# A change to a kernel

A Trainium2 kernel in raw Bass. Each change is traced through the code before it is run; then its result is given, and at the end why.

## The inputs

From the reference program:

~~~python
kernel_name = 'mk_adj_resnorm_d4_adj_r2_ac0af1'
~~~

The reference program's inputs, by name, type and shape:

~~~text
x: float32 [16, 512, 256]
adj: float32 [512, 512]
L0_gnn_weight: float32 [256, 256]
L0_gnn_bias: float32 [256]
L1_gnn_w_qkv: float32 [256, 768]
L1_gnn_w_proj: float32 [256, 256]
L1_gnn_b_proj: float32 [256]
L1_gnn_ln_gamma: float32 [256]
L1_gnn_ln_beta: float32 [256]
L2_gnn_w3_w: float32 [256, 512]
L2_gnn_w3_b: float32 [256]
L2_gnn_u3_w: float32 [256, 256]
L2_gnn_u3_b: float32 [256]
L2_gnn_w4_w: float32 [256, 512]
L2_gnn_w4_b: float32 [256]
L2_gnn_w5_w: float32 [256, 512]
L2_gnn_w5_b: float32 [256]
L2_gnn_u5_w: float32 [256, 256]
L2_gnn_u5_b: float32 [256]
L3_gnn_Wq: float32 [256, 256]
L3_gnn_bq: float32 [256]
L3_gnn_Wk: float32 [256, 256]
L3_gnn_bk: float32 [256]
L3_gnn_Wv: float32 [256, 256]
L3_gnn_bv: float32 [256]
L3_gnn_Wo: float32 [256, 256]
L3_gnn_bo: float32 [256]
~~~

## The kernel

This version passes the check below. Parts that the changes do not touch are left out, as marked.

~~~python
from collections import namedtuple
from contextlib import ExitStack
import concourse.bass as bass
from concourse import mybir
F32 = mybir.dt.float32
F32R = mybir.dt.float32r
BF16 = mybir.dt.bfloat16
ALU = mybir.AluOpType
ACT = mybir.ActivationFunctionType
AX_X = mybir.AxisListType.X
P = 128
BANKS = 8
STREAMS = 3
# ... lines 14 to 16 left out
GRU_STEPS = 3
AHEAD = 3
P_RING = 3
PT_RING = 8
STACKED = 3
SPARE = 8
SHIFTS = 2
SUMS_RING = 2
HI, LO = 0, 1
WARM = 17
PARTS = 2
class Signal:
    def __init__(self, sem, steps):
        self.sem, self.steps, self.next = sem, list(steps), 0
        self.place = {step: i for i, step in enumerate(self.steps)}
    def at(self, step, it=0):
        return it * len(self.steps) + self.place[step] + 1
    def all(self, steps):
        return max(self.at(step) for step in steps)
    def raised_by(self, instruction, step):
        assert self.steps[self.next % len(self.steps)] == step, (self.sem, self.steps[self.next % len(self.steps)], step)
        instruction.then_inc(self.sem, 1)
        self.next += 1
TILE_US = {"scores": 0.31, "stt": 0.61, "exp": 0.71, "transpose": 0.36, "recip": 0.12, "rsum": 0.62}
# ... lines 41 to 45 left out
DVE_US = {"scale": 0.4, "w0": 1.66, "mom_o": 0.88, "norm_o": 2.52, "rows2": 1.14, "h": 2.06, "res2": 1.55, "proj3": 1.55,
          "out1": 0.34, "b0": 1.25}
POOL_US = {"scale": 2.35, "beta": 2.35, "bo": 2.35, "out3": 0.7}
# ... lines 49 to 63 stand in the diff
    kind, what = key[:2]
    if kind == "raw":
        return RAW_US[what]
    if kind == "prep":
        return (PREP_US.get(key[2], 0.6) if key[2] not in TURNED or key[1] == "DVE" else 0.6), 0.2
    if kind == "load" and what < STREAMS:
        return FIRST_US
    if kind in TILE_US:
# ... lines 72 to 115 left out
    kind, what = key[:2]
    if kind == "prep":
        return f"prep {key[2]}"
    if kind in ("pe", "act", "dve", "pool"):
        b = key[2]
        if what in FIRST and b < STREAMS and (what not in ("q", "k", "v") or key[3] == 1) and (
                what != "rstd" or key[3] == "n0"):
# ... lines 123 to 126 left out
    if kind in ("scores", "stt", "sum", "st", "exp", "mask") and what < FIRST_TILES:
# ... lines 128 to 130 left out
def took(piece, engine=None):
# ... lines 132 to 134 left out
        self.queues, self.by_engine, self.banks = {}, {}, {}
    def add(self, queue, engines, key, *after, opens=(), frees=(), takes=None):
        engines = (engines,) if isinstance(engines, str) else engines
        us, late = nominal(key)
        us = us if takes is None else takes
        self.queues.setdefault(queue, []).append(Piece(key, engines, us, late, after, opens, frees))
    def ways(self):
        pieces, then, waits = {}, {}, {}
# ... lines 143 to 149 left out
        for key in line:
# ... lines 151 to 155 left out
        for key in reversed(line):
# ... lines 157 to 164 left out
        self.by_engine = {}
# ... lines 166 to 202 left out
def adj_resnorm_kernel(nc, x, adj, w0, b0, wqkv, wproj, bproj, gamma, beta, w3, w3b, u3, u3b, w4, w4b,
                       w5, w5b, u5, u5b, wq, bq, wk, bk, wv, bv, wo, bo, out):
    B, N, D = x.shape
    H = 8
    HD = D // H
    NT = N // P
    FT = D // P
    HG = P // HD
    G = H // HG
    HALVES = 2
    QH = N // HALVES
    QT = QH // P
    SCALE = float(HD) ** -0.5
    GROUP = HG * QT
    GROUPS = G * HALVES
# ... lines 218 to 222 left out
    STRAIGHT = {unit for unit in UNITS if unit[0] == 3 or unit in STRAIGHT_FIRST}
    unit_at = {unit: i for i, unit in enumerate(UNITS)}
    TILES = len(UNITS) * SIDE
    place_of, users = {}, {}
    turn = 0
    for layer, b, g in UNITS:
# ... lines 229 to 240 left out
    def tile_of(t):
        i, r = divmod(t, SIDE)
        half, r = divmod(r, GROUP)
        h, q = divmod(r, QT)
        return *UNITS[i], half, h, q
    def half_of(grp):
        layer, b, g, half, *_ = tile_of(grp * GROUP)
        return layer, b, g * HALVES + half
    def group_at(layer, b, gh):
        return unit_at[layer, b, gh // HALVES] * HALVES + gh % HALVES
    def straight(t):
        return UNITS[t // SIDE] in STRAIGHT
    def in_rows(t):
        return divmod(t % (HALVES * GROUP), NT)
    def in_columns(t):
        return divmod(t % GROUP, HG)
    def loads_of(layer, b, g, h):
        at = place_of[layer, b, g, h]
# ... lines 259 to 264 left out
        layer, b, g, h = mine[n - 1]
        return ("stt" if (layer, b, g) in STRAIGHT else "exp"), last_of_head(layer, b, g, h)
    def last_of_head(layer, b, g, h):
        after = (unit_at[layer, b, g] + 1) * SIDE
# ... lines 269 to 271 left out
    later_groups = [grp for grp in range(len(UNITS) * HALVES) if straight(grp * GROUP)]
    later_at = {grp: i for i, grp in enumerate(later_groups)}
    order = Order()
    add = order.add
# ... lines 276 to 294 left out
    later = ("o1", "q3", "k3", "v3", "o3")
# ... lines 296 to 304 left out
    for name, ready in zip(turned, (("prep", "DVE", "w3-w4"), ("prep", "DVE", "w4"), ("prep", "DVE", "w5"), ("raw", "gru"),
                                    ("prep", "ACT", "half_u5"))):
        add("turned", "PE", ("prep", "PE", name), ready, opens=[("turn", name)])
        add(("turned", "ACT"), "ACT", ("prep", "ACT", name), ("prep", "PE", name))
        add(("turned", "DVE"), "DVE", ("prep", "DVE", f"lo_{name}"), ("prep", "ACT", name), frees=[("turn", name)])
# ... lines 310 to 318 stand in the diff
        return ("dve", "b0", b) if what == "scale" and b < STREAMS else ("pool", what, b)
    for n, (what, of) in enumerate(ROWS[1:], 1):
        add("rows", "SP", ("row", n), *[added(ROWS[n - 1][0], b) for b in ROWS[n - 1][1]],
            *([("raw", "bo_sum")] if what == "bo" else []))
    for b in bs:
        j = b % STREAMS
        pe, act, dve, pool, sp = ((e, j) for e in ("pe", "act", "dve", "pool", "sp"))
# ... lines 326 to 340 left out
        for tp in range(NT // 2):
            add(pe, "PE", ("pe", "w0", b, tp), ("dve", "ax", b, FT - 1), ("prep", "DVE", "lo_w0"),
                opens=[("w0", b, tp)])
# ... lines 344 to 348 left out
        for layer in (1, 3):
            if layer == 3:
                o_done = ("pool", "out3", group_at(1, b, GROUPS - 1))
                for tp in range(NT // 2):
                    add(pe, "PE", ("pe", "proj1", b, tp), o_done, opens=[("proj1", b, tp)])
                    add(dve, "DVE", ("dve", "proj1", b, tp), ("pe", "proj1", b, tp),
                        frees=[("proj1", b, tp)])
# ... lines 356 to 374 left out
                for s in range(GRU_STEPS):
# ... lines 376 to 395 left out
                    for o in range(FT):
                        add(pe, "PE", ("pe", "c", b, s, o), ("pool", "rh", b, s, FT - 1))
                        add(act, "ACT", ("act", "c", b, s, o), ("pe", "c", b, s, o))
                        add(dve, "DVE", ("dve", "h", b, s, o), ("act", "c", b, s, o), ("act", "zt", b, s, o),
                            frees=[("c", b, s, o)])
# ... lines 401 to 408 left out
                for tp in range(NT // 2):
                    add(dve, "DVE", ("dve", "res2", b, tp), ("pe", "hT", b, GRU_STEPS - 1, tp),
                        frees=[("hT", b, GRU_STEPS - 1, tp)])
# ... lines 412 to 418 left out
            row = "beta" if layer == 1 else "bo"
            add(pool, "POOL", ("pool", row, b), ("dve",) + xT + (FT - 1,), ("row", row_at[row, b]))
            for g in range(G):
                for x_ in "qk":
                    add(pe, "PE", ("pe", x_, b, layer, g), ("dve",) + xT + (FT - 1,), ("prep", "DVE", "lo_qkv1"),
                        opens=[(x_, b, layer, g)])
                    evacuated(b, (x_, b, layer), g)
                for h in range(HG):
# ... lines 427 to 429 left out
                        last = last_in_place(layer, b, g, h)
                        behind = [last] if last else []
# ... lines 432 to 438 stand in the diff
        o_done = [("pool", "out3", group_at(3, b, GROUPS - 2 + tp)) for tp in range(NT // 2)]
        for tp in range(NT // 2):
            add(pe, "PE", ("pe", "proj3", b, tp), o_done[tp], opens=[("proj3", b, tp)])
            add(dve, "DVE", ("dve", "proj3", b, tp), ("pe", "proj3", b, tp), ("pool", "bo", b),
                ("stt", last_of_head(3, b, 1, 1)),
                frees=[("proj3", b, tp)])
# ... lines 445 to 448 left out
    sides = [(b, g, hp) for layer, b, g in UNITS if (layer, b, g) not in STRAIGHT for hp in range(HG // SHIFTS)]
    side_at = {side: i // (HG // SHIFTS) for i, side in enumerate(sides)}
# ... lines 451 to 460 stand in the diff
    first_tiles = [t for t in range(TILES) if not straight(t)]
    later_tiles = [t for t in range(TILES) if straight(t)]
    for n, t in enumerate(first_tiles):
        layer, b, g, *_ = tile_of(t)
        h, q = in_rows(t)
        behind = [("sum", first_tiles[n - AHEAD])] if n >= AHEAD else []
        if h == 0 and q == 0 and side_at[b, g, 0]:
            behind.append(("minT",) + sides[sides.index((b, g, 0)) - 1])
# ... lines 469 to 475 stand in the diff
        layer, b, g, half, h, q = tile_of(t)
        add("scores3", "PE", ("scores", t), ("stack", layer, b, g, h),
            *([("stt", later_tiles[n - AHEAD])] if n >= AHEAD else []), opens=[("scores", t)])
    for t in range(TILES):
        layer, b, g, half, *_ = tile_of(t)
        grp = t // GROUP
        last = ("values", grp - 1, PARTS - 1)
# ... lines 483 to 489 stand in the diff
            if row % GROUP == GROUP - 1:
                hp = row // GROUP
# ... lines 492 to 500 left out
            add("exp1", "ACT", ("exp", t), ("st", t), takes=FIRST_LAYER_US["exp"])
            add("mask", "DVE", ("mask", t), ("exp", t), *held, frees=[("st", t)])
# ... lines 503 to 513 stand in the diff
            add("stt3", "DVE", ("stt", t), ("scores", t), *([("transpose", older)] if older is not None else []),
                frees=[("scores", t)])
            two_back = later_at[grp] - 2
# ... lines 517 to 520 left out
            if t % GROUP == GROUP - 1:
# ... lines 522 to 525 left out
                for part in range(PARTS):
                    done = part == PARTS - 1
                    add("values", "PE", ("values", grp, part), *(() if part else tail),
# ... lines 529 to 536 stand in the diff
    col, at = {}, 0
    for name in ("w0", "q1", "k1", "v1", "o1", "q3", "k3", "v3", "o3", "w3", "w4", "w5", "u3", "u5"):
        col[name] = at
# ... lines 540 to 544 left out
    with ExitStack() as ctx:
        def sb(name, shape, dt=F32):
            return ctx.enter_context(nc.sbuf_tensor(name, shape, dt))
        def sem(name):
            return ctx.enter_context(nc.semaphore(name))
# ... lines 550 to 552 left out
        mask1 = sb("mask1", [P, NT, N], BF16)
        mask3 = sb("mask3", [P, NT, N])
        rows = sb("rows", [P, 3, D])
        before_ident = sb("before_ident", [P, HG * NT + P])
        row_least, ident = before_ident[:, 0:HG * NT], before_ident[:, HG * NT:HG * NT + P]
# ... lines 558 to 562 left out
            return few[:, taken - n:taken]
        cols = of_few(5 * FT).rearrange("p (i f) -> p i f", i=5)
        dinv, power, least, one, spare = (of_few(n) for n in (NT, NT, P_RING, 1, SPARE))
# ... lines 566 to 575 stand in the diff
            qk.append(sb(f"qk{j}", [P, 2, 2, FT * N], F32R))
            qk32.append(nc.alloc_sbuf_tensor_at(f"qk32_{j}", [P, 2, 2, FT * N], F32, offset=base))
            gate.append(nc.alloc_sbuf_tensor_at(f"gate{j}", [P, 2, FT, N], F32, offset=base))
# ... lines 579 to 581 left out
        stats = [qk32[j][:, 1, 0, 0:6 * NT].rearrange("p (t c) -> p t c", t=NT) for j in js]
        at = nc.sbuf_base
        stack = sb("stack", [P, 2, HG, N], F32R)
# ... lines 585 to 591 stand in the diff
        pt_v = PT[:, :, :].rearrange("p r (k q) -> p r k q", k=NT)
        v_v = [vh[j][:, :].rearrange("p (t d) -> p t d", t=NT) for j in js]
# ... lines 594 to 605 left out
        bo_sum = nc.dram_tensor("bo_sum", [1, D], F32, kind="Internal").ap()
# ... lines 607 to 612 left out
        full = [Signal(sem(f"bank{i}_full"), order.on_bank[i]) for i in range(BANKS)]
        x_loaded = [sem(f"x_loaded{j}") for j in js]
        stacked = {at: sem("stacked_" + "_".join(map(str, at))) for at in users}
        ones_stacked = [sem(f"ones_stacked{j}") for j in js]
        stored = [sem(f"stored{j}") for j in js]
        adj_loaded, w0_loaded, rows_loaded, qkv1_loaded, gru_loaded, rest_loaded, small_loaded = (
            sem(f"{name}_loaded") for name in ("adj", "w0", "rows", "qkv1", "gru", "rest", "small"))
# ... lines 620 to 627 stand in the diff
        dve_mark = sem("dve_mark")
        steps_h = [f"h{s}{i}" for s in range(GRU_STEPS - 1) for i in range(2)]
        nat_steps = [f"x{t}" for t in range(NT)] + ["rows2"] + steps_h
# ... lines 631 to 644 left out
        def signals(name, steps):
            return [Signal(sem(f"{name}{j}"), steps) for j in js]
# ... lines 647 to 651 left out
        out_lo = signals("out_lo", [f"o{n}{g}" for n in (1, 3) for g in range(GROUPS)])
        qk_hi = signals("qk_hi", qk_steps[1] + a_steps + qk_steps[3])
        qk_lo = signals("qk_lo", qk_steps[1] + a_steps + qk_steps[3])
        v_ready = signals("v_ready", [f"v{n}{tp}" for n in (1, 3) for tp in range(NT // 2)])
# ... lines 656 to 673 left out
        groups = range(len(UNITS) * HALVES)
        shifted1 = Signal(sem("shifted1"), first_tiles)
        shifted3 = Signal(sem("shifted3"), later_tiles)
        exped1 = Signal(sem("exped1"), first_tiles)
        exped3 = Signal(sem("exped3"), later_tiles)
        moved = {e: [key[1] for key in order.by_engine[e] if key[0] == "pt"] for e in ("ACT", "DVE")}
        pt_act = Signal(sem("pt_act"), moved["ACT"])
# ... lines 681 to 687 stand in the diff
        neg_lo = Signal(sem("neg_lo"), sides)
# ... lines 689 to 695 stand in the diff
                sig = shifted3 if straight(b) else first_summed
# ... lines 697 to 702 stand in the diff
                sig = pt_act if order.engine_of["pt", b] == "ACT" else pt_dve
                return sig, sig.at(b)
# ... lines 705 to 723 left out
            else:
                of, step = {"a": (qk_lo, "a"), "z": (gate_z, "z"), "c": (new_h, "h"),
# ... lines 726 to 728 left out
        def place(*name):
            return bank[order.banks[name]]
        def wait_free(pe, *name):
            uses = order.on_bank[order.banks[name]]
            n = uses.index(name)
            if n and uses[n - 1] != ("warm", 0):
                sig, value = last_read(*uses[n - 1])
                pe.wait_ge(sig.sem, value)
        def fill(instruction, *name):
            full[order.banks[name]].raised_by(instruction, name)
# ... lines 739 to 742 left out
        def wait_full(eng, *name):
            bank_full = full[order.banks[name]]
            eng.wait_ge(bank_full.sem, bank_full.at(name))
        def wait_sig(eng, sig, step, b):
            eng.wait_ge(sig.sem, sig.at(step, b // STREAMS))
# ... lines 748 to 751 left out
                    eng.wait_ge(sig.sem, sig.at(last))
        def least_at(h, q):
# ... lines 754 to 765 stand in the diff
        def pt_slots(grp, h):
            at = (grp * GROUP + h * QT) % PT_RING
# ... lines 768 to 770 left out
        plain = {"w0": slice(0, col["q1"]), "qkv1": slice(col["q1"], col["o1"]),
                 **{name: slice(col[name], col[name] + D) for name in later}}
        @block.sync
        def _(sp):
            def weights(names, loaded):
                for name, w in names:
                    c = col[name]
                    sp.dma_start(raw[:, :, c:c + w.shape[1]], w.rearrange("(k p) c -> p k c", p=P)).then_inc(loaded, 16)
            def small(to, vectors, loaded):
# ... lines 780 to 782 left out
            def raw_loads(what):
                if what == "adj":
                    sp.dma_start(adj_n, adj.rearrange("(t p) m -> p t m", p=P)).then_inc(adj_loaded, 16)
# ... lines 786 to 800 left out
                    sp.wait_ge(prep_dve.sem, prep_dve.at("bo"))
# ... lines 802 to 806 left out
            for key in order.by_engine["SP"]:
# ... lines 808 to 824 left out
                elif key[0] == "load":
                    b = key[1]
                    if b >= STREAMS:
                        for h in range(HG):
                            at, loads = loads_of(3, b - STREAMS, 1, h)
                            sp.wait_ge(stacked[at], loads)
# ... lines 831 to 833 left out
                    else:
                        sp.dma_start(res[b][:, :, :], x_v[b]).then_inc(x_loaded[b], 16)
                elif key[0] == "store":
                    b = key[1]
                    wait_sig(sp, norm_ready[b % STREAMS], f"n3{NT - 1}", b)
                    sp.dma_start(out_v[b], res[b % STREAMS][:, :, :]).then_inc(stored[b % STREAMS], 16)
                elif key[0] == "negrow":
                    b, g, hp = key[1:]
                    sp.wait_ge(neg_lo.sem, neg_lo.at((b, g, hp)))
                    if side_at[b, g, hp]:
                        sp.wait_ge(shift_row[hp], side_at[b, g, hp] * 16 * 2 * SHIFTS)
                    for s in (HI, LO):
                        r = STACKED * HD + s
                        for h in range(hp * SHIFTS, (hp + 1) * SHIFTS):
# ... lines 848 to 856 stand in the diff
                    sp.dma_start(qk[j][rs, :, 1, 0:N].bitcast(F32), stack[rs, 1, 0:2, :].bitcast(F32)).then_inc(ones_stacked[j], 16)
                else:
                    _, layer, b, g, h = key
                    j = b % STREAMS
                    wait_sig(sp, qk_lo[j], f"k{layer}{g}", b)
                    if layer == 1 and b < 2 and g == 0:
                        sp.wait_ge(prep_dve.sem, len(prep_dve.steps))
                        sp.wait_ge(prep_pool.sem, len(prep_pool.steps))
                        sp.wait_ge(bo_stored, 16)
                    at = place_of[layer, b, g, h]
                    last = last_in_place(layer, b, g, h)
                    if at[0] == "own":
                        for i in range(HG):
                            of, loads = loads_of(layer, b, 0, i)
                            sp.wait_ge(stacked[of], loads)
                    elif last and last[0] == "exp":
                        sp.wait_ge(exped1.sem, exped1.at(last[1]))
                    elif last:
                        sp.wait_ge(shifted3.sem, shifted3.at(last[1]))
                    rs = slice(h * HD, (h + 1) * HD)
                    both = qk[j][rs, :, :, g * N:(g + 1) * N].bitcast(F32)
                    to = (qk[j][:, h, :, 0:N] if at[0] == "own" else stack[:, :, at[1], :]).bitcast(F32)
                    flat = both.rearrange("p i s n -> p (i s) n")
                    for c, parts in enumerate((flat[:, 0:4:3, :], flat[:, 0:3:2, :], flat[:, 1:3, :])):
                        sp.dma_start(to[c * HD:(c + 1) * HD], parts).then_inc(stacked[at], 16)
            for j in js:
                sp.wait_ge(stored[j], len(bs[j::STREAMS]) * 16)
        @block.gpsimd
        def _(pool):
# ... lines 886 to 891 stand in the diff
            prep_pool.raised_by(k, "ident")
            def bias_columns():
# ... lines 894 to 898 left out
                pool.wait_ge(prep_pool.sem, prep_pool.at("r"))
                prep_pool.raised_by(pool.tensor_scalar(cols[:, 2:4, :], cols[:, 2:4, :], 0.5, None, ALU.mult), "half")
            def powers():
                pool.wait_ge(prep_dve.sem, prep_dve.at("some"))
# ... lines 903 to 929 left out
            def output_lo(grp):
                layer, b, gh = half_of(grp)
# ... lines 932 to 955 left out
                gru_lo[j].raised_by(i, f"{step}{s}{f}")
            def sums_of(grp):
# ... lines 958 to 967 stand in the diff
                rsum_ready.raised_by(i, grp)
            for key in order.by_engine["POOL"]:
                if key[0] == "prep" and key[2] == "pow":
# ... lines 971 to 976 stand in the diff
                    rstds(*key[2:])
                elif key[1] == "oadd":
# ... lines 979 to 988 left out
        def _(act):
# ... lines 990 to 1031 left out
            def exp(t):
                layer, b, g, half, h, q = tile_of(t)
                grp = t // GROUP
                if not straight(t):
                    wait_full(act, "st", t)
# ... lines 1037 to 1040 left out
                if t % GROUP == 0 and later_at[grp] >= 2:
                    act.wait_ge(rsum_ready.sem, rsum_ready.at(later_groups[later_at[grp] - 2]))
                p = probs[:, t % P_RING, :]
                k = act.activation(p, p, ACT.Exp, bias=least[:, t % P_RING:t % P_RING + 1], scale=-1.0,
                                   accum_out=sums[:, later_at[grp] % 2, q * HG + h:q * HG + h + 1])
                exped3.raised_by(k, t)
            def sum_row(t):
# ... lines 1048 to 1061 stand in the diff
                if t >= PT_RING and not pe_has_passed(("values", (t - PT_RING) // GROUP, PARTS - 1), by=("transpose", t)):
                    wait_full(act, "values", (t - PT_RING) // GROUP)
                k = act.activation(PT[:, t % PT_RING, :], place("transpose", t)[:, :], ACT.Copy)
                pt_act.raised_by(k, t)
            def shift_hi(b, g, hp):
                wait_full(act, "minT", b, g, hp)
# ... lines 1068 to 1073 stand in the diff
                rb_ready.raised_by(k, grp)
            def output_hi(grp):
                layer, b, gh = half_of(grp)
# ... lines 1077 to 1080 left out
            def scale(b, t):
                j = b % STREAMS
                act.wait_ge(x_loaded[j], b // STREAMS * 16 * 2 + 16)
                if b < STREAMS and t == 0:
                    act.wait_ge(prep_dve.sem, prep_dve.at("dinv"))
# ... lines 1086 to 1142 left out
            for key in order.by_engine["ACT"]:
# ... lines 1144 to 1146 left out
                    exp(key[1])
                elif key[0] == "sum":
# ... lines 1149 to 1154 stand in the diff
                    factors(key[2])
                elif key[1] == "out2":
# ... lines 1157 to 1185 left out
        def _(dve):
            prep = prep_dve.raised_by
            def prepare(what):
                if what == "deg":
                    dve.wait_ge(adj_loaded, 16)
                    prep(dve.tensor_reduce(out=deg[:, 0, :], in_=adj_n, axis=AX_X, op=ALU.add), "sum")
                    dve.wait_ge(prep_dve.sem, prep_dve.at("sum"))
# ... lines 1193 to 1212 left out
                elif what == "w3-w4":
                    dve.wait_ge(prep_dve.sem, prep_dve.at("w4"))
# ... lines 1215 to 1219 left out
                elif what[3:] in turned:
                    name = what[3:]
                    dve.wait_ge(prep_act.sem, prep_act.at(name))
# ... lines 1223 to 1231 stand in the diff
            aparts = [0]
            def apart():
# ... lines 1234 to 1262 left out
            def shift(t):
                layer, b, g, half, h, q = tile_of(t)
# ... lines 1265 to 1275 left out
                else:
# ... lines 1277 to 1279 left out
                    k = dve.tensor_tensor_reduce(
                        out=probs[:, t % P_RING, :], in0=place("scores", t)[:, :],
                        in1=(mask1 if layer == 1 else mask3)[:, half * QT + q, :], scale=1.0, scalar=3.4e38, op0=ALU.add, op1=ALU.min,
                        accum_out=least[:, t % P_RING:t % P_RING + 1])
# ... lines 1284 to 1286 left out
                k = dve.scalar_tensor_tensor(shifts(b, g, hp, LO), place("minT", b, g, hp)[0:SHIFTS * NT, 0:P], -1.0,
                                             shifts(b, g, hp, HI).bitcast(F32), ALU.mult, ALU.subtract)
                neg_lo.raised_by(k, (b, g, hp))
            def only_edges(t):
# ... lines 1291 to 1296 left out
                elif grp:
                    wait_full(dve, "values", grp - 1)
# ... lines 1299 to 1303 left out
            def move_pt(t):
                wait_full(dve, "transpose", t)
                if t >= PT_RING and not pe_has_passed(("values", (t - PT_RING) // GROUP, PARTS - 1), by=("transpose", t)):
                    wait_full(dve, "values", (t - PT_RING) // GROUP)
                k = dve.tensor_copy(PT[:, t % PT_RING, :], place("transpose", t)[:, :])
                pt_dve.raised_by(k, t)
            def reciprocals(grp):
                if grp in later_at:
                    dve.wait_ge(exped3.sem, exped3.at(grp * GROUP + GROUP - 1))
                    k = dve.reciprocal(group_sums(grp), group_sums(grp))
                    recip_ready.raised_by(k, grp)
# ... lines 1315 to 1325 stand in the diff
                wait_sig(dve, *after, b)
                if name[0] == "proj3":
                    wait_sig(dve, biased[j], "bo", b)
# ... lines 1329 to 1355 left out
                    k = dve.scalar_tensor_tensor(res[j][:, t, :], place("w0", b, tp)[:, i * D:(i + 1) * D],
                                                 dinv[:, t:t + 1], x_rows(b, t), ALU.mult, ALU.add)
# ... lines 1358 to 1465 left out
        def _(pe):
# ... lines 1467 to 1471 left out
                        pe.wait_ge(prep_pool.sem, prep_pool.at("ident"))
# ... lines 1473 to 1478 left out
                    pe.wait_ge(prep_pool.sem, prep_pool.at("ident"))
# ... lines 1480 to 1543 left out
            def scores(t):
                layer, b, g, half, h, q = tile_of(t)
                wait_free(pe, "scores", t)
                if not straight(t):
                    h, q = in_rows(t)
                    half = 0
# ... lines 1550 to 1557 left out
            def least_rows(b, g, hp):
                name = ("minT", b, g, hp)
                wait_free(pe, *name)
                pe.wait_ge(shifted1.sem, shifted1.at(unit_at[1, b, g] * SIDE + (hp + 1) * GROUP - 1))
                at = least_at(hp * SHIFTS, 0)
                k = pe.transpose(place(*name)[:, 0:P], before_ident[:, at:at + P], ident)
                fill(k, *name)
            def columns(t):
# ... lines 1566 to 1571 stand in the diff
                        pe.wait_ge(ones_stacked[b % STREAMS], 16 * len([c for c in turned_own if c % STREAMS == b % STREAMS and c <= b]))
                rs = slice(0, STACKED * HD + 2)
                for c in range(2):
# ... lines 1575 to 1578 left out
            def edge_values(grp, part):
                layer, b, g, *_ = tile_of(grp * GROUP)
                j, dst = b % STREAMS, place("values", grp)
                if part == 0:
                    wait_free(pe, "values", grp)
                    if half_of(grp)[2] % HALVES == 0:
                        wait_sig(pe, v_ready[j], f"v{layer}{NT // 2 - 1}", b)
                pe.wait_ge(masked.sem, masked.at(grp * GROUP + (part + 1) * HG - 1))
                for c in range(2):
                    m = 2 * part + c
                    for h in range(HG):
                        at = (g * HG + h) * HD
                        k = pe.matmul(dst[h * HD:(h + 1) * HD, 0:QH], v_v[j][:, m, at:at + HD],
                                      PT[:, part * HG + h, c * QH:(c + 1) * QH], start=(m == 0), stop=(m == NT - 1))
# ... lines 1593 to 1599 stand in the diff
                for q in range(QT):
                    k = pe.transpose(dst[:, QH + q * P:QH + (q + 1) * P], rsum[:, q, :], ident[:, :])
                fill(k, "values", grp)
# ... lines 1603 to 1609 left out
            def values(grp, part):
                layer, b, g, *_ = tile_of(grp * GROUP)
                j, dst = b % STREAMS, place("values", grp)
                if part == 0:
                    wait_free(pe, "values", grp)
                    if half_of(grp)[2] % HALVES == 0:
                        wait_sig(pe, v_ready[j], f"v{layer}{NT // 2 - 1}", b)
                    wait_pt(pe, grp * GROUP + GROUP - 1)
# ... lines 1618 to 1657 left out
            for key in order.by_engine["PE"]:
# ... lines 1659 to 1661 left out
                    scores(key[1])
                elif key[0] == "transpose":
# ... lines 1664 to 1669 stand in the diff
                    edge_values(*key[1:])
                elif key[0] == "values":
                    values(*key[1:])
                elif key[1] == "ax":
# ... lines 1674 to 1677 left out
                    if f == 0 and b < STREAMS:
                        pe.wait_ge(prep_dve.sem, prep_dve.all(adjs))
# ... lines 1680 to 1686 left out
                elif key[1] == "w0":
                    b, tp = key[2:]
                    wait_free(pe, "w0", b, tp)
                    wait_sig(pe, feat_lo[b % STREAMS], f"ax{FT - 1}", b)
                    if b < STREAMS:
                        pe.wait_ge(prep_dve.sem, prep_dve.at("lo_w0"))
# ... lines 1693 to 1706 left out
                        pe.wait_ge(prep_dve.sem, prep_dve.at("lo_qkv1"))
# ... lines 1708 to 1721 left out
def kernel(**inputs):
# ... lines 1723 to 1728 left out
    for name in _INS:
        a = _np.ascontiguousarray(inputs[name])
        arrays[f"in_{name}_dram"] = a
        args.append(nc.dram_tensor(f"in_{name}_dram", a.shape, _mybir.dt.from_np(a.dtype), kind="ExternalInput").ap())
    shape = inputs["x"].shape
    args.append(nc.dram_tensor("out_dram", shape, _mybir.dt.float32, kind="ExternalOutput").ap())
# ... lines 1735 to 1737 left out
~~~

## The check

Each version is built for the chip and then run in the instruction-level simulator with its race detector on. The run must end, and the outputs must be finite and agree with the reference within bounds. A version can fail by a data race, a semaphore race, a deadlock, NaN or inf, wrong values, a read of memory that it has not written, or a refusal by the build. The simulator fills memory that was never written with NaN and refuses most reads of bytes that still belong to an earlier tile. The race detector takes semaphore waits and drains, with what follows from them, as order. Queue order serves between TensorE's matmuls and transposes, except in the row-tile case below; on another engine it does not order a compute instruction's write after an earlier compute instruction's read, whatever the distance. It also counts as data races, when nothing orders them, two engines on one PSUM bank and 32-partition quadrant, reads included; two matmuls from different row tiles of one tiling mode into one bank and quadrant; and two Pool instructions in which different Q7 cores both read or both write the same 16 partitions, the cores being counted from each operand's start partition. A wait on an engine's compute instruction covers its earlier compute instructions. Most reads of SBUF or PSUM bytes last written under another tensor's name are refused, padding included.

## Change 1, to the kernel above

~~~diff
--- before.py
+++ after.py
@@ -49,15 +49,15 @@
 SP_US = {"row": 0.6, "load": 0.6, "store": 0.6, "stack": 1.9}
 LATE = {"scores": 0.13, "stt": 0.11, "exp": 0.05, "transpose": 0.28, "pt": 0.13, "recip": 0.22, "rsum": 0.1, "values": 0.28,
         "pe": 0.2, "act": 0.14, "dve": 0.11, "pool": 0.15, "row": 2.0, "load": 3.5, "store": 3.0, "stack": 2.4}
-LATE |= {"st": 0.13, "mask": 0.11, "sum": 0.05, "minT": 0.28, "neg": 0.14, "neglo": 0.11, "negrow": 2.0, "onerow": 2.0}
-TILE_US |= {"st": 0.24, "mask": 0.61, "sum": 0.67, "minT": 0.16, "neg": 0.22, "neglo": 0.2, "negrow": 2.4, "onerow": 0.6}
+LATE |= {"recT": 0.28, "rec": 0.14, "recout": 2.2, "factor": 2.6, "st": 0.13, "mask": 0.11, "sum": 0.05, "minT": 0.28, "neg": 0.14, "neglo": 0.11, "negrow": 2.0, "onerow": 2.0}
+TILE_US |= {"recT": 0.12, "rec": 0.2, "recout": 0.6, "factor": 2.4, "st": 0.24, "mask": 0.61, "sum": 0.67, "minT": 0.16, "neg": 0.22, "neglo": 0.2, "negrow": 2.4, "onerow": 0.6}
 FIRST_LAYER_US = {"scores": 0.24, "exp": 0.48}
 TO_PE = 0.2
 PREP_US = {"deg": 2.65, "mask1": 1.21, "mask3": 1.6, "warm": 3.6, "w3": 0.7, "w4": 0.7, "w3-w4": 0.7, "w5": 0.7, "dinv": 0.1, "pow": 1.05, "q1": 0.6, "q3": 0.6,
            "cols": 1.6, "bv": 0.6, "bo": 0.4, "hi_qkv1": 1.5, "lo_qkv1": 1.7,
-           "lo_q3": 0.6, "hi_q3": 0.5, "bo_sum": 0.1}
-RAW_US = {"adj": (0.6, 4.9), "w0": (0.6, 6.7), "rows": (1.2, 3.0), "qkv1": (0.6, 8.4), "gru": (4.0, 11.2), "rest": (4.0, 8.7),
-          "small": (6.0, 3.5), "bo_sum": (0.6, 3.0)}
+           "lo_q3": 0.6, "hi_q3": 0.5, "bo_sum": 0.1, "ones": 2.0}
+RAW_US = {"adj": (0.6, 4.9), "w0": (0.6, 6.7), "rows": (1.2, 8.8), "qkv1": (0.6, 8.4), "gru": (4.0, 11.2), "rest": (4.0, 8.7),
+          "small": (6.0, 6.0), "bo_sum": (0.6, 3.0)}
 FIRST_US = (0.6, 7.0)
 TURNED = ("w3", "w4", "w5", "u3", "u5")
 def nominal(key):
@@ -310,9 +310,9 @@
     add("biases_pool", "POOL", ("prep", "POOL", "cols"), ("raw", "small"), ("raw", "rows"))
     add("biases", "PE", ("prep", "PE", "bv"), ("raw", "small"), ("raw", "rest"), opens=[("bv", 0)])
     add("biases", "DVE", ("prep", "DVE", "bo"), ("prep", "PE", "bv"), frees=[("bv", 0)])
-    add("ones", "DVE", ("prep", "DVE", "ones"), ("prep", "DVE", "lo_w0"), ("prep", "DVE", "lo_qkv1"),
+    add("ones", "POOL", ("prep", "POOL", "ones"), ("prep", "DVE", "lo_w0"), ("prep", "DVE", "lo_qkv1"),
         *(("prep", "DVE", f"lo_{name}") for name in later), ("prep", "DVE", "bo"))
-    prepared = [("prep", "DVE", name) for name in ("ones", "lo_w0", "lo_qkv1", *(f"lo_{name}" for name in later), "lo_u5", "mask1",
+    prepared = [("prep", "DVE", name) for name in ("lo_w0", "lo_qkv1", *(f"lo_{name}" for name in later), "lo_u5", "mask1",
                                                      "dinv", adjs[-1])]
     prepared += [("prep", "DVE", "mask3"), ("prep", "POOL", "cols"), ("raw", "bo_sum")]
     def added(what, b):
@@ -432,7 +432,7 @@
                     add(sp, "SP", ("stack", layer, b, g, h), ("dve", "k", b, layer, g),
                         *(prepared if layer == 1 and b < 2 and g == 0 else []), *behind)
                 if layer == 1 and g and (layer, b, g) not in STRAIGHT:
-                    add(sp, "SP", ("onerow", b), *[("stack", layer, b, 0, i) for i in range(HG)])
+                    add(sp, "SP", ("onerow", b), ("prep", "POOL", "ones"), *[("stack", layer, b, 0, i) for i in range(HG)])
             for tp in range(NT // 2):
                 add(pe, "PE", ("pe", "v", b, layer, tp), ("prep", "PE", "w4"), ("prep", "PE", "w5"), opens=[("v", b, layer, tp)])
                 add(act, "ACT", ("act", "v", b, layer, tp), ("pe", "v", b, layer, tp), frees=[("v", b, layer, tp)])
@@ -451,10 +451,7 @@
     turned_own = [b for b in bs if (1, b, 1) not in STRAIGHT]
     def sums_before(b, g):
         n = side_at[b, g, 0] - SUMS_RING
-        if n < 0:
-            return None
-        b, g, hp = sides[n * HG // SHIFTS]
-        return group_at(1, b, g * HALVES)
+        return sides[n * HG // SHIFTS][:2] if n >= 0 else None
     def least_before(t):
         n = first_tiles.index(t) - SIDE
         return first_tiles[n] if n >= 0 else None
@@ -469,7 +466,7 @@
         add("scores1", "PE", ("scores", t), ("stack", 1, b, g, h), *behind, opens=[("scores", t)], takes=FIRST_LAYER_US["scores"])
     for n, t in enumerate(first_tiles):
         layer, b, g, *_ = tile_of(t)
-        add("st", "PE", ("st", t), ("negrow", b, g, in_columns(t)[1] // SHIFTS), *([("onerow", b)] if g else []),
+        add("st", "PE", ("st", t), ("prep", "POOL", "ones"), ("negrow", b, g, in_columns(t)[1] // SHIFTS), *([("onerow", b)] if g else []),
             *([("values", t // GROUP - 1, 0)] if t >= GROUP and t % GROUP else []),
             *([("mask", first_tiles[n - AHEAD])] if n >= AHEAD else []), opens=[("st", t)])
     for n, t in enumerate(later_tiles):
@@ -483,7 +480,7 @@
         if not straight(t):
             row, i = t % (HALVES * GROUP), in_columns(t)[0]
             read = sums_before(b, g)
-            sums_read = [("rsum", read), ("rsum", read + 1)] if read is not None else []
+            sums_read = [("rec", *read)] if read is not None else []
             older = least_before(t)
             add("stt1", "DVE", ("stt", t), ("scores", t), *([("sum", older)] if older is not None else []))
             add("sum1", "ACT", ("sum", t), ("stt", t), *sums_read, frees=[("scores", t)])
@@ -503,11 +500,13 @@
             if t % GROUP == GROUP - 1:
                 if half == 0:
                     add("recip1", "DVE", ("recip", grp), ("sum", grp * GROUP + SIDE - 1))
-                add("rsum", "POOL", ("rsum", grp), ("recip", grp - half),
-                    *([("pool", "out3", grp - 1)] if grp else []))
+                    add("spread", "PE", ("recT", b, g), ("recip", grp), opens=[("recT", b, g)])
+                    add("spread", "ACT", ("rec", b, g), ("recT", b, g), ("act", "v", b, 1, NT // 2 - 1), frees=[("recT", b, g)])
+                    add("spread", "SP", ("recout", b, g), ("rec", b, g))
+                    add("spread", "SP", ("factor", b, g), ("recout", b, g))
                 for part in range(PARTS):
                     add("values", "PE", ("values", grp, part), ("mask", grp * GROUP + (part + 1) * HG - 1),
-                        *([("rsum", grp)] if part else []), ("act", "v", b, layer, NT // 2 - 1),
+                        ("act", "v", b, layer, NT // 2 - 1),
                         opens=() if part else [("values", grp)])
         else:
             older = before_in_ring(t)
@@ -529,8 +528,12 @@
                         *([("rsum", grp)] if done else []), ("act", "v", b, layer, NT // 2 - 1),
                         opens=() if part else [("values", grp)])
         if t % GROUP == GROUP - 1:
-            add("out", "ACT", ("act", "out0", grp), ("values", grp, PARTS - 1))
-            add("out_dve", "DVE", ("dve", "out1", grp), ("act", "out0", grp), frees=[("values", grp)])
+            if straight(t):
+                add("out", "ACT", ("act", "out0", grp), ("values", grp, PARTS - 1))
+                add("out_dve", "DVE", ("dve", "out1", grp), ("act", "out0", grp), frees=[("values", grp)])
+            else:
+                add("out_dve", "DVE", ("dve", "out1", grp), ("values", grp, PARTS - 1), ("factor", b, g),
+                    *([("pool", "out3", grp - 1)] if grp else []), frees=[("values", grp)])
             add("out", "ACT", ("act", "out2", grp), ("dve", "out1", grp))
             add("out_pool", "POOL", ("pool", "out3", grp), ("act", "out2", grp))
     order.run()
@@ -566,10 +569,12 @@
         mv = [of_few(2 * NT).rearrange("p (t c) -> p t c", t=NT) for j in js]
         res = [sb(f"res{j}", [P, NT, D]) for j in js]
         vh = [sb(f"vh{j}", [P, NT * D]) for j in js]
-        feat = []
+        feat, feat32 = [], []
         for j in js:
             feat2_at = nc.sbuf_base
+            feat_at = nc.sbuf_base
             feat.append(sb(f"feat{j}", [P, 2, FT, N], F32R))
+            feat32.append(nc.alloc_sbuf_tensor_at(f"feat32_{j}", [P, 2, FT, N], F32, offset=feat_at))
         qk, gate, qk32 = [], [], []
         for j in js:
             base = nc.sbuf_base
@@ -585,7 +590,7 @@
         PT = sb("PT", [P, PT_RING, NT * P])
         probs = sb("probs", [P, P_RING, N])
         sums = sb("sums", [P, 2, QT * HG])
-        first_sums = sb("first_sums", [P, SUMS_RING, HALVES, QT * HG])
+        first_sums = sb("first_sums", [P, SUMS_RING, HD])
         o32 = sb("o32", [P, QH])
         assert nc.sbuf_top >= nc.sbuf_base, nc.sbuf_base
         rsum = o32[:, :].rearrange("p (q c) -> p q c", q=QT)
@@ -620,8 +625,10 @@
         bo_stored = sem("bo_stored")
         row_loaded = sem("row_loaded")
         parts_of = {"deg": ["sum", "least", "some"], "cols": ["bq", "z", "r", "c", "half"]}
-        prep_pool = Signal(sem("prep_pool"), ["zero", "power", "one", "ident"] + [
-            step for key in order.by_engine["POOL"] if key[0] == "prep" for step in parts_of.get(key[2], [key[2]])])
+        prep_pool = Signal(sem("prep_pool"), ["zero", "power", "one", "sums", "ident"] + [
+            step for key in order.by_engine["POOL"] if key[0] == "prep" and key[2] != "ones"
+            for step in parts_of.get(key[2], [key[2]])])
+        ones_laid = sem("ones_laid")
         prep_dve = Signal(sem("prep_dve"), [step for key in order.by_engine["DVE"] if key[0] == "prep"
                                             for step in parts_of.get(key[2], [key[2]])])
         prep_act = Signal(sem("prep_act"), [key[2] for key in order.by_engine["ACT"] if key[0] == "prep"])
@@ -681,7 +688,7 @@
         pt_dve = Signal(sem("pt_dve"), moved["DVE"])
         recip_ready = Signal(sem("recip_ready"), later_groups)
         first_recip = Signal(sem("first_recip"), [grp for grp in groups if grp not in later_at and grp % HALVES == 0])
-        rsum_ready = Signal(sem("rsum_ready"), groups)
+        rsum_ready = Signal(sem("rsum_ready"), later_groups)
         first_summed = Signal(sem("first_summed"), first_tiles)
         first_groups = [grp for grp in groups if grp not in later_at]
         neg_hi = Signal(sem("neg_hi"), sides)
@@ -689,7 +696,12 @@
         shift_row = [sem(f"shift_row{hp}") for hp in range(HG // SHIFTS)]
         masked = Signal(sem("masked"), first_tiles)
         half_read = Signal(sem("half_read"), first_groups)
-        rb_ready = Signal(sem("rb_ready"), groups)
+        rb_ready = Signal(sem("rb_ready"), later_groups)
+        turned_units = [(b, g) for b, g, hp in sides if hp == 0]
+        rec_moved = Signal(sem("rec_moved"), turned_units)
+        inverse_stored = sem("inverse_stored")
+        factor_laid = sem("factor_laid")
+        inverses = nc.dram_tensor("inverses", [len(turned_units), HG * NT, P], F32, kind="Internal").ap()
         o32_ready = Signal(sem("o32_ready"), groups)
         def last_read(kind, b, *at):
             if kind == "scores":
@@ -697,6 +709,8 @@
                 return sig, sig.at(b)
             if kind == "st":
                 return masked, masked.at(b)
+            if kind == "recT":
+                return rec_moved, rec_moved.at((b, *at))
             if kind == "minT":
                 return neg_lo, neg_lo.at((b, *at))
             if kind == "transpose":
@@ -754,12 +768,13 @@
             return (HG - SHIFTS - h // SHIFTS * SHIFTS + h % SHIFTS) * NT + q
         def shifts(b, g, hp, s):
             at = hp * QH + s * P
-            return feat[b % STREAMS][0:SHIFTS * NT, LO, g, at:at + P]
+            return feat[b % STREAMS][0:SHIFTS * NT, HI, g, at:at + P]
+        def inverse_sums(b, g):
+            return feat32[b % STREAMS][HD:HD + HG * NT, HI, g, 0:P]
+        def unit_sums(b, g):
+            return first_sums[:, side_at[b, g, 0] % SUMS_RING, :]
         def group_sums(grp):
-            layer, b, g, half, *_ = tile_of(grp * GROUP)
-            if grp in later_at:
-                return sums[:, later_at[grp] % 2, :]
-            return first_sums[:, side_at[b, g, 0] % SUMS_RING, half, :]
+            return sums[:, later_at[grp] % 2, :]
         def side(layer, b, g, h, i):
             where, *at = place_of[layer, b, g, h]
             return qk[at[0]][:, at[1], i, 0:N] if where == "own" else stack[:, i, at[0], :]
@@ -848,9 +863,22 @@
                             i = h % SHIFTS * NT
                             sp.dma_start(side(1, b, g, h, 0)[r:r + 1, :].bitcast(F32).rearrange("p (q n) -> p q n", q=NT),
                                          shifts(b, g, hp, s)[i:i + NT, :].bitcast(F32)).then_inc(shift_row[hp], 16)
+                elif key[0] == "recout":
+                    b, g = key[1:]
+                    sp.wait_ge(rec_moved.sem, rec_moved.at((b, g)))
+                    sp.dma_start(inverses[turned_units.index((b, g))], inverse_sums(b, g)).then_inc(inverse_stored, 16)
+                elif key[0] == "factor":
+                    b, g = key[1:]
+                    n = turned_units.index((b, g))
+                    sp.wait_ge(inverse_stored, 16 * (n + 1))
+                    for h in range(HG):
+                        to = feat32[b % STREAMS][h * HD:(h + 1) * HD, LO, g, :]
+                        row = inverses[n, h * NT:(h + 1) * NT, :].rearrange("q n -> (q n)")
+                        sp.dma_start(to, row.partition_broadcast(HD)).then_inc(factor_laid, 16)
                 elif key[0] == "onerow":
                     j = key[1] % STREAMS
                     rs = slice(STACKED * HD, STACKED * HD + 2)
+                    sp.wait_ge(ones_laid, 1)
                     for i in range(HG):
                         of, loads = loads_of(1, key[1], 0, i)
                         sp.wait_ge(stacked[of], loads)
@@ -886,6 +914,7 @@
             prep_pool.raised_by(pool.memset(ident[:, :], 0.0), "zero")
             prep_pool.raised_by(pool.memset(power[:, :], -0.5), "power")
             prep_pool.raised_by(pool.memset(one[:, :], 1.0), "one")
+            prep_pool.raised_by(pool.memset(first_sums[:, :, HG * NT:HD], 0.0), "sums")
             pool.wait_ge(prep_pool.sem, prep_pool.at("one"))
             k = pool.affine_select(out=ident[:, :], in_=ident[:, :], compare_op=ALU.not_equal, fill=1.0, base=0,
                                    pattern=[[-1, P]], channel_multiplier=1)
@@ -958,10 +987,7 @@
                 if grp:
                     layer, b, gh = half_of(grp - 1)
                     wait_sig(pool, out_lo[b % STREAMS], f"o{layer}{gh}", b)
-                if grp in later_at:
-                    pool.wait_ge(recip_ready.sem, recip_ready.at(grp))
-                else:
-                    pool.wait_ge(first_recip.sem, first_recip.at(grp - grp % HALVES))
+                pool.wait_ge(recip_ready.sem, recip_ready.at(grp))
                 i = pool.tensor_tensor(rsum.rearrange("p q (h d) -> p (q h) d", h=HG),
                                        group_sums(grp).unsqueeze(2).broadcast_to([P, QT * HG, HD]),
                                        one[:, :].unsqueeze(2).broadcast_to([P, QT * HG, HD]), ALU.mult)
@@ -971,6 +997,9 @@
                     powers()
                 elif key[0] == "prep" and key[2] == "cols":
                     bias_columns()
+                elif key[0] == "prep":
+                    pool.wait_ge(prep_dve.sem, prep_dve.all(["bo"] + [f"lo_{name}" for name in plain]))
+                    pool.memset(stack[STACKED * HD:STACKED * HD + 2, 1, :, :].bitcast(F32), 1.0).then_inc(ones_laid, 1)
                 elif key[0] == "rsum":
                     sums_of(key[1])
                 elif key[1] == "rstd":
@@ -1048,14 +1077,9 @@
                 layer, b, g, *_ = tile_of(t)
                 h, q = in_rows(t)
                 act.wait_ge(shifted1.sem, shifted1.at(t))
-                read = sums_before(b, g)
-                if h == 0 and q == 0 and read is not None:
-                    for grp in (read, read + 1):
-                        act.wait_ge(rsum_ready.sem, rsum_ready.at(grp))
                 p = place("scores", t)[:, :]
                 k = act.activation(p, p, ACT.Exp, bias=row_least[:, least_at(h, q):least_at(h, q) + 1], scale=-1.0,
-                                   accum_out=first_sums[:, side_at[b, g, 0] % SUMS_RING, q // QT,
-                                                        q % QT * HG + h:q % QT * HG + h + 1])
+                                   accum_out=unit_sums(b, g)[:, h * NT + q:h * NT + q + 1])
                 first_summed.raised_by(k, t)
             def move_pt(t):
                 wait_full(act, "transpose", t)
@@ -1068,6 +1092,11 @@
                 wait_sig(act, v_ready[b % STREAMS], f"v1{NT // 2 - 1}", b)
                 k = act.activation(shifts(b, g, hp, HI), place("minT", b, g, hp)[0:SHIFTS * NT, 0:P], ACT.Copy, scale=-1.0)
                 neg_hi.raised_by(k, (b, g, hp))
+            def move_inverse(b, g):
+                wait_full(act, "recT", b, g)
+                wait_sig(act, v_ready[b % STREAMS], f"v1{NT // 2 - 1}", b)
+                k = act.activation(inverse_sums(b, g), place("recT", b, g)[0:HG * NT, 0:P], ACT.Copy)
+                rec_moved.raised_by(k, (b, g))
             def factors(grp):
                 wait_full(act, "values", grp)
                 k = act.activation(o32[:, :], place("values", grp)[:, QH:2 * QH], ACT.Copy)
@@ -1149,6 +1178,8 @@
                     sum_row(key[1])
                 elif key[0] == "neg":
                     shift_hi(*key[1:])
+                elif key[0] == "rec":
+                    move_inverse(*key[1:])
                 elif key[0] == "pt":
                     move_pt(key[1])
                 elif key[1] == "out0":
@@ -1223,9 +1254,6 @@
                     c = col[name]
                     prep(dve.tensor_tensor(W[:, LO, :, c:c + D], place("turn", name)[:, :].rearrange("p (k c) -> p k c", k=FT),
                                            W[:, HI, :, c:c + D].bitcast(F32), ALU.subtract), what)
-                elif what == "ones":
-                    dve.wait_ge(prep_dve.sem, prep_dve.all(["bo"] + [f"lo_{name}" for name in plain]))
-                    prep(dve.memset(stack[STACKED * HD:STACKED * HD + 2, 1, :, :].bitcast(F32), 1.0), what)
                 elif what == "bo":
                     wait_full(dve, "bv", 0)
                     prep(dve.tensor_tensor(raw_bo, place("bv", 0)[0:HD, 0:D], raw_bo, ALU.add), what)
@@ -1315,11 +1343,21 @@
                 else:
                     layer, b, g, *_ = tile_of(grp * GROUP)
                     dve.wait_ge(first_summed.sem, first_summed.at(grp * GROUP + SIDE - 1))
-                    both = first_sums[:, side_at[b, g, 0] % SUMS_RING, :, :]
+                    both = unit_sums(b, g)[:, 0:HG * NT]
                     first_recip.raised_by(dve.reciprocal(both, both), grp)
             def output(grp):
-                dve.wait_ge(rb_ready.sem, rb_ready.at(grp))
-                k = dve.tensor_tensor(o32[:, :], place("values", grp)[:, 0:QH], o32[:, :], ALU.mult)
+                by = o32[:, :]
+                if grp in later_at:
+                    dve.wait_ge(rb_ready.sem, rb_ready.at(grp))
+                else:
+                    layer, b, g, half, *_ = tile_of(grp * GROUP)
+                    dve.wait_ge(factor_laid, 16 * HG * (turned_units.index((b, g)) + 1))
+                    if grp:
+                        of, c, gh = half_of(grp - 1)
+                        wait_sig(dve, out_lo[c % STREAMS], f"o{of}{gh}", c)
+                    wait_full(dve, "values", grp)
+                    by = feat32[b % STREAMS][:, LO, g, half * QH:(half + 1) * QH]
+                k = dve.tensor_tensor(o32[:, :], place("values", grp)[:, 0:QH], by, ALU.mult)
                 o32_ready.raised_by(k, grp)
             def residual(b, name, tag, tp, after):
                 j = b % STREAMS
@@ -1566,6 +1604,8 @@
                 layer, b, g, half, *_ = tile_of(t)
                 i, h = in_columns(t)
                 wait_free(pe, "st", t)
+                if t == first_tiles[0]:
+                    pe.wait_ge(ones_laid, 1)
                 if half == 0 and i == 0 and h % SHIFTS == 0:
                     pe.wait_ge(shift_row[h // SHIFTS], (side_at[b, g, h // SHIFTS] + 1) * 16 * 2 * SHIFTS)
                     if g and h == 0:
@@ -1593,7 +1633,14 @@
                 if part == 0:
                     half_read.raised_by(k, grp)
                 else:
-                    row_factors(grp)
+                    fill(k, "values", grp)
+            def inverse_rows(b, g):
+                name = ("recT", b, g)
+                wait_free(pe, *name)
+                pe.wait_ge(prep_pool.sem, prep_pool.at("sums"))
+                pe.wait_ge(first_recip.sem, first_recip.at(unit_at[1, b, g] * HALVES))
+                k = pe.transpose(place(*name)[0:HD, 0:P], unit_sums(b, g), ident)
+                fill(k, *name)
             def row_factors(grp):
                 dst = place("values", grp)
                 pe.wait_ge(rsum_ready.sem, rsum_ready.at(grp))
@@ -1664,6 +1711,8 @@
                     transposes(key[1])
                 elif key[0] == "minT":
                     least_rows(*key[1:])
+                elif key[0] == "recT":
+                    inverse_rows(*key[1:])
                 elif key[0] == "st":
                     columns(key[1])
                 elif key[0] == "values" and key[1] not in later_at:
~~~

### Trace

1. The diff, in order.
- Timing tables: new keys `recT`, `rec`, `recout`, `factor`, `ones`; ordering estimates only.
- `ones` moves from DVE to POOL and leaves `prepared`; `onerow` and `st` depend on it.
- `sums_before` returns `(b, g)`; `sums_read` becomes `("rec", ...)`.
- Turned first-layer groups lose `rsum`, `out0` and `row_factors`. They gain `recT` (PE, one PSUM bank), `rec` (ACT), `recout` and `factor` (SP).
- `feat32_j`: an F32 alias over `feat{j}`.
- `first_sums` becomes `[P, 2, HD]`; Pool zeroes its upper columns (step `sums`).
- New semaphores `ones_laid`, `rec_moved`, `inverse_stored`, `factor_laid`; new DRAM tensor `inverses`; `rsum_ready` and `rb_ready` cover `later_groups` only.
- `shifts` moves from plane LO to plane HI of `feat`; `inverse_sums` is in plane HI, the factors in plane LO.
- `sum_row` loses its `rsum_ready` waits and writes column `h * NT + q`.
- `output` multiplies by `feat32[..., LO, g, ...]`.

2. Sizes. `rs = slice(0, STACKED * HD + 2)` with STACKED = 3, and `flat[:, 0:4:3]` stacking, fit HD = 32, D = 256, HG = 4, G = 2, FT = 2. `PT` rows of `NT * P` are copied from a whole bank, so N = 512, NT = 4, QH = 256, QT = 2, GROUP = 8. SIDE = `HALVES * GROUP` = 16. `HG * NT` = 16. `first_sums` grows from 32 to 64 floats per partition, 128 bytes; the total cannot be formed.

3. `unit_sums`, index and first write. ACT writes columns `h*4 + q`, 0 to 15. Pool zeroes 16 to 31 in both slots. `inverse_rows` waits `prep_pool.at("sums")` = 4 and `first_recip`, so all 32 columns are written before the transpose. Shape: input `[128, 32]`, output `[0:32, 0:128]`, fp32. The Signal list `zero, power, one, sums, ident` matches the emission order, and `affine_select` still waits for value 3.

4. Reuse of a `first_sums` slot. Unit n writes slot n % 2, which the transpose `recT` of unit n-2 read on PE. The removed block held the only waits for that reuse. Is the write still ordered after that read? `sums_read` puts `("rec", n-2)` ahead of `sum` in ACT's emission, and `move_inverse` begins with `wait_full(act, "recT", b, g)`, raised by the transpose itself. That semaphore wait stands earlier in ACT's stream than the `sum_row` of unit 2, so it covers PE's read, and the DVE reciprocal before it through `first_recip`. Units 0 and 1 have `n < 0` and find fresh slots.

5. `inverse_sums` against `shifts`. `shifts` takes partitions 0 to 7, columns `hp*256 + s*128`, plane HI. `inverse_sums` takes partitions 32 to 47, columns 0 to 127, same plane. The partitions are disjoint. ACT reads PSUM partitions 0 to 15 and writes SBUF from partition 32, a quadrant start; fp32 both sides. `wait_sig(act, v_ready, "v11", b)` puts the write after the v matmuls of b. The lines by which q, k and v read `feat` are left out. `recout` reads under `feat32_j`, the name ACT wrote, after `rec_moved`.

6. `shifts` in plane HI. Both parts `s` = HI, LO stay under the name `feat{j}`. `shift_hi` keeps the `v_ready` wait, the DVE part reads what ACT wrote, and `negrow` waits `neg_lo`. The move frees plane LO, slice g, for the factors; the lines ahead of the DVE part are left out.

7. `inverse_stored`. Both SP adds go to queue `"spread"` in the order recout 0, factor 0, recout 1. Factor n waits `16*(n+1)`: 16, 32, and so on. Recout n+1 is issued only after SP has passed that wait, so one DMA is in flight at a time and the value has a single meaning.

8. Factor values. Row `h*4 + q` of `inverses[n]`, flattened `(q n)`, is 512 reciprocals of head h in query order. They are broadcast to partitions `32h` to `32h+31`. `edge_values` writes `dst[h*HD:(h+1)*HD, 0:QH]` with queries along the free side, and `by` takes columns `half*256` onward. The layout agrees. The destination names each element once; the DMA page of the Trainium skill, "DMA: Bandwidth & Descriptors", allows a repeating source.

9. `factor_laid`. Each unit adds 4 × 16 = 64. DVE waits `16 * HG * (index + 1)`: 64 for unit 0, 128 for unit 1, 64 × len at the last. Can DMAs of unit n+1 be in flight while DVE waits for unit n's count? What holds factor n+1: `inverse_stored`, `rec_moved` n+1, `recT` n+1, `first_recip` n+1, `sum` of unit n+1's last tile, its `stt` and `scores`.
- SP issues factor n+1 with no wait on `factor_laid` and none on `o32_ready`. Compare `negrow`, which carries `sp.wait_ge(shift_row[hp], side_at[...] * 16 * 2 * SHIFTS)` before it adds to the same kind of shared counter. The `factor` branch has no such line.
- The `scores1` chain depends on `sum` three tiles back and on `minT` of the previous side, not on `out1` or `factor` of unit n. The `SUMS_RING = 2` ring exists so that unit n+1's sums run while unit n is still being finished. Unit n's second pass (16 `st`, `exp`, `mask` tiles, then `values`) precedes its `out1`.
- So factor 1 is issued with no wait on `factor_laid` for factor 0's four DMAs. If the two units' DMAs were in flight together, the value 64 could be made of, say, 48 from unit 0 and 16 from unit 1. The same DMA page warns of exactly this: with two DMAs in flight on one semaphore, the later one's engines can fill the count before the earlier has landed, and completion is not in issue order.
- It is closed only if DVE emits `output(2n)` before `recip` of unit n+1, since its wait would then reach SP through `recT`, `rec` and `recout`. That order comes from `order.run()`, whose lines are left out. No added dependency asks for it. It has to hold for every pair of turned units, and `recip` n+1 needs 16 first-pass tiles while `output(2n)` needs `minT`, `neg`, `negrow` with its 2.4 + 2.0 µs, 8 second-pass tiles and the spread chain.

10. `o32`. `output` for first groups now waits `out_lo` of group grp-1, the wait that `sums_of` carried, and `wait_full(dve, "values", grp)`, filled by the last matmul. `sums_of` for a straight group keeps its own `out_lo` wait. One PSUM input and one SBUF input, both from partition 0.

11. `ones`. Pool writes SBUF partitions 96 and 97 after the same `prep_dve.all(...)` wait. PE waits `ones_laid` at `first_tiles[0]`, and `onerow` waits too. Stack DMAs write partitions 0 to 95 and no longer wait for it; the bytes are disjoint. One increment, waits for 1.

12. Name hand-back. After `output` reads plane LO under `feat32_j`, `out2` and `out3` write `feat` under its own name; their lines are left out. They follow `o32_ready` by the adds `out2` after `out1`, and half 0's columns are apart from half 1's if they index by `gh`.

13. Weighing. Steps 3 to 8, 10 and 11 close on printed lines. As traced, step 9 does not: `factor_laid` takes 64 more from the next unit with no printed wait on `factor_laid` between, and the guard that `shift_row` has is missing. It depends on the emitted schedule, so it is likely rather than certain. Below it rank a name or ordering fault on `feat32_j` in unseen lines. The forecast is a semaphore race on `factor_laid`.

Verdict before the run: it fails with a semaphore race (chance of passing: 33 in 100).

### Result

The version failed with a data race.

~~~text
RaceCondition: Serialization hazard (Pool instruction with Q7 core 6 writing SBUF partitions 96-111 then Pool instruction with Q7 core 0 writing SBUF partitions 96-111): the earlier instruction is Pool instruction #25 and engine Pool is only synchronized with Pool instructions through #22 when the current instruction issues; two Q7 cores both reading, or both writing, the same 16 SBUF partitions at the same time can corrupt data and hang the Pool engine (seen on trn2 hardware). Make the Pool engine wait for the earlier instruction's completion before it issues the current one.
Earlier instruction:
I-2439 :  PL TensorTensor wait:S[row_loaded]>=32 out=[dt.float32@res0_set:[[1024, 128], [1, 1024]]] in=[dt.float32@res0_set:[[1024, 128], [1, 1024]], dt.float32@rows_set:[[768, 128], [0, 4], [1, 256]]] op=AluOpType.add  update:S[biased0]++1
Current instruction:
I-2441 :  PL Memset wait:S[prep_dve]>=26 out=[dt.float32@stack_set+395264:[[4096, 2], [1, 2048]]] mode=Const constant=1065353216  update:S[ones_laid]++1
~~~

## Trying a fix

The message names two Pool instructions with no completion wait between them. #25, the add into `res0`, starts at partition 0, so core 6 writes partitions 96-111. The `ones` memset starts at `STACKED * HD` = 96, so core 0 writes partitions 96 and 97. Its only printed wait, `prep_dve` >= 26, concerns DVE; Pool is synchronized with itself only through #22. Moving `ones` from DVE to POOL set this off. The same slip stands on the other side: the next Pool instruction may write 96-111 with core 6 while the memset runs. A repair needs Pool to wait for its latest instruction before the memset and for `ones_laid` after it. The schedule picks the neighbour, so `Signal` records the last count raised instead of a fixed step being named.

~~~diff
--- before.py
+++ after.py
@@ -38,4 +38,5 @@
         instruction.then_inc(self.sem, 1)
         self.next += 1
+        Signal.latest = self.sem, self.next
 TILE_US = {"scores": 0.31, "stt": 0.61, "exp": 0.71, "transpose": 0.36, "recip": 0.12, "rsum": 0.62}
 PT_US = {"ACT": 0.48, "DVE": 0.61}
@@ -1000,5 +1001,7 @@
                 elif key[0] == "prep":
                     pool.wait_ge(prep_dve.sem, prep_dve.all(["bo"] + [f"lo_{name}" for name in plain]))
+                    pool.wait_ge(*Signal.latest)
                     pool.memset(stack[STACKED * HD:STACKED * HD + 2, 1, :, :].bitcast(F32), 1.0).then_inc(ones_laid, 1)
+                    pool.wait_ge(ones_laid, 1)
                 elif key[0] == "rsum":
                     sums_of(key[1])
~~~

The first wait takes the count that the preceding Pool instruction raises, `biased0` here, and covers earlier ones; the second covers the memset before any later instruction. Both await Pool's own earlier work, so no cycle arises. This rests on the engine bodies being emitted one after another and on the neighbour raising its count through `Signal`, which is likely. The larger risk is the fault of step 9 on `factor_laid`, which this failure may have hidden. Chance of passing: 50 in 100.

The patched version passed the check.

The pass confirms that the patch removes the reported pair and deadlocks nothing; the patched version was not run on a chip. The wait on `Signal.latest` orders the reported pair, and `ones` stays on Pool. `pool.wait_ge(ones_laid, 1)` guards the memset against the Pool instruction after it; no run tested either wait alone. That the neighbour raises its count through `raised_by` rested on left-out lines, as the forecast said.

## Why change 1 failed

The deciding rule stands in the check: two Pool instructions with nothing to order them race when different Q7 cores both read or both write the same 16 partitions, the cores being counted from each operand's start partition. The tensors may differ. Before the change the memset was a DVE instruction, outside this rule. The Trainium skill, "GPSIMD Engine Reference", states that consecutive Pool instructions are no barrier between cores; the message adds that corruption and hangs were seen on trn2.

The trace in hindsight. Step 11 went wrong. It checked the readers of the ones and the stack DMAs, noted that "the bytes are disjoint", and never looked at the memset's neighbours on Pool. It treated the `prep_dve` wait that sufficed on DVE as sufficient on Pool, though other Pool work, such as the `rsum` product in `sums_of`, covers `P` partitions from 0. Step 13 was wrong to count step 11 as closed. It also said too much of steps 5 and 6, which themselves name left-out lines. Step 9 drew its closing condition too narrowly with "only if": any chain of waits that leads from the `factor_laid` wait in `output(2n)` to SP's issue of factor n+1 would close it, for instance through ACT or through the bank wait before `recT`, and not only DVE's own order.

The forecast of a semaphore race on `factor_laid` named the wrong fault. The patched version leaves the `factor` branch as it was and passed, so the check found no such race in the order that was emitted. Step 9 had said that the outcome depends on left-out lines.

To carry over. When an instruction moves to Pool, count the Q7 cores of each operand from that operand's start partition, for it and for the Pool instructions around it. Then check that a completion wait or an explicit drain separates it from each of those, before and after, where different cores both read or both write the same 16 partitions, even in another tensor.
